# Key/value projections for the next sequence block issued as half units spread over the scan slots, with router and input-split stages re-timed

A Trainium2 kernel in raw Bass, reviewed for correctness before it was run.

## The reference

~~~python
import numpy as np
import jax
import jax.numpy as jnp
def _softmax(x, axis=-1):
    return jax.nn.softmax(x, axis=axis)
def _gelu(x):
    return jax.nn.gelu(x, approximate=True)
def _silu(x):
    return jax.nn.silu(x)
def _sigmoid(x):
    return jax.nn.sigmoid(x)
def _layernorm(x, axis=-1, eps=1e-05):
    m = jnp.mean(x, axis=axis, keepdims=True)
    v = jnp.var(x, axis=axis, keepdims=True)
    return (x - m) / jnp.sqrt(v + eps)
def _scatter_add(tgt, idx, src, axis=0):
    return tgt.at[idx].add(src)
def _segment_sum(src, seg, n):
    return jax.ops.segment_sum(src, seg, n)
kernel_name = 'mk_seq_postln_d1_jaxref_r4_426656'
def setup_inputs(seed: int=0):
    np.random.seed(seed)
    _w = jnp.asarray
    def _L0_attn_setup():
        import jax, jax.numpy as jnp
        import numpy as np
        from jax import lax
        H = 16
        MB = 16
        LR = 1.0
        ROPE_BASE = 10000.0
        LN_EPS = 1e-05
        def _rotate_half(u):
            u1, u2 = jnp.split(u, 2, axis=-1)
            return jnp.concatenate([-u2, u1], axis=-1)
        key = jax.random.key(seed)
        ks = jax.random.split(key, 4)
        B, S, D = (4, 1024, 512)
        x = jax.random.normal(ks[0], (B, S, D), dtype=jnp.float32)
        scale = 1.0 / np.sqrt(D)
        Wk = jax.random.normal(ks[1], (D, D), dtype=jnp.float32) * scale
        Wv = jax.random.normal(ks[2], (D, D), dtype=jnp.float32) * scale
        Wo = jax.random.normal(ks[3], (D, D), dtype=jnp.float32) * scale
        ln_gamma = jnp.ones((D,), dtype=jnp.float32)
        ln_beta = jnp.zeros((D,), dtype=jnp.float32)
        return {'x': x, 'Wk': Wk, 'Wv': Wv, 'Wo': Wo, 'ln_gamma': ln_gamma, 'ln_beta': ln_beta}
    _L0_attn_in = _L0_attn_setup()
    def _L0_ffn_setup():
        import jax, jax.numpy as jnp
        import numpy as np
        H = 512
        E = 8
        TOPK = 2
        I_MOE = 256
        I_SH = 1024
        def _silu_and_mul(gu):
            g, u = jnp.split(gu, 2, axis=-1)
            return jax.nn.silu(g) * u
        key = jax.random.key(seed)
        ks = jax.random.split(key, 6)
        s = lambda *sh: 1.0 / np.sqrt(sh[-2])
        hidden_states = jax.random.normal(ks[0], (2, 256, H), dtype=jnp.float32)
        w_gate = jax.random.normal(ks[1], (H, E), dtype=jnp.float32) * (1.0 / np.sqrt(H))
        w_gate_up = jax.random.normal(ks[2], (E, H, 2 * I_MOE), dtype=jnp.float32) * (1.0 / np.sqrt(H))
        w_down = jax.random.normal(ks[3], (E, I_MOE, H), dtype=jnp.float32) * (1.0 / np.sqrt(I_MOE))
        w_sh_gate_up = jax.random.normal(ks[4], (H, 2 * I_SH), dtype=jnp.float32) * (1.0 / np.sqrt(H))
        w_sh_down = jax.random.normal(ks[5], (I_SH, H), dtype=jnp.float32) * (1.0 / np.sqrt(I_SH))
        return {'hidden_states': hidden_states, 'w_gate': w_gate, 'w_gate_up': w_gate_up, 'w_down': w_down, 'w_sh_gate_up': w_sh_gate_up, 'w_sh_down': w_sh_down}
    _L0_ffn_in = _L0_ffn_setup()
    _d = {'L0_attn_x': _L0_attn_in['x'], 'L0_attn_Wk': _L0_attn_in['Wk'], 'L0_attn_Wv': _L0_attn_in['Wv'], 'L0_attn_Wo': _L0_attn_in['Wo'], 'L0_attn_ln_gamma': _L0_attn_in['ln_gamma'], 'L0_attn_ln_beta': _L0_attn_in['ln_beta'], 'L0_ffn_w_gate': _L0_ffn_in['w_gate'], 'L0_ffn_w_gate_up': _L0_ffn_in['w_gate_up'], 'L0_ffn_w_down': _L0_ffn_in['w_down'], 'L0_ffn_w_sh_gate_up': _L0_ffn_in['w_sh_gate_up'], 'L0_ffn_w_sh_down': _L0_ffn_in['w_sh_down']}
    _x0 = _d['L0_attn_x']
    _d['L0_attn_x'] = jax.random.normal(jax.random.fold_in(jax.random.key(seed), 1), (4, 512, 512), dtype=_x0.dtype)
    del _x0
    return _d
def reference(L0_attn_x, L0_attn_Wk, L0_attn_Wv, L0_attn_Wo, L0_attn_ln_gamma, L0_attn_ln_beta, L0_ffn_w_gate, L0_ffn_w_gate_up, L0_ffn_w_down, L0_ffn_w_sh_gate_up, L0_ffn_w_sh_down):
    def _L0_attn_ref(x, Wk, Wv, Wo, ln_gamma, ln_beta):
        import jax, jax.numpy as jnp
        import numpy as np
        from jax import lax
        H = 16
        MB = 16
        LR = 1.0
        ROPE_BASE = 10000.0
        LN_EPS = 1e-05
        def _rotate_half(u):
            u1, u2 = jnp.split(u, 2, axis=-1)
            return jnp.concatenate([-u2, u1], axis=-1)
        B, S, Dm = x.shape
        Dh = Dm // H
        k = (x @ Wk.T).reshape(B, S, H, Dh).transpose(0, 2, 1, 3)
        v = (x @ Wv.T).reshape(B, S, H, Dh).transpose(0, 2, 1, 3)
        inv_freq = 1.0 / ROPE_BASE ** (jnp.arange(0, Dh, 2, dtype=jnp.float32) / Dh)
        t = jnp.arange(S, dtype=jnp.float32)
        freqs = t[:, None] * inv_freq[None, :]
        emb = jnp.concatenate([freqs, freqs], axis=-1)
        cos, sin = (jnp.cos(emb), jnp.sin(emb))
        k = k * cos + _rotate_half(k) * sin
        nmb = S // MB
        k_c = k.reshape(B, H, nmb, MB, Dh).transpose(2, 0, 1, 3, 4)
        v_c = v.reshape(B, H, nmb, MB, Dh).transpose(2, 0, 1, 3, 4)
        W0 = jnp.broadcast_to(jnp.eye(Dh, dtype=x.dtype), (B, H, Dh, Dh))
        inv_n = 2.0 / (MB * Dh)
        def step(W, kv):
            kc, vc = kv
            z = jnp.einsum('bhsd,bhde->bhse', kc, W)
            grad = jnp.einsum('bhsd,bhse->bhde', kc, (z - vc) * inv_n)
            return (W - LR * grad, z)
        _, zs = lax.scan(step, W0, (k_c, v_c))
        out = zs.transpose(1, 2, 0, 3, 4).reshape(B, H, S, Dh)
        out = out.transpose(0, 2, 1, 3).reshape(B, S, Dm)
        mu = jnp.mean(out, axis=-1, keepdims=True)
        var = jnp.var(out, axis=-1, keepdims=True)
        out = (out - mu) * lax.rsqrt(var + LN_EPS) * ln_gamma + ln_beta
        return out @ Wo.T
    def _L0_ffn_ref(hidden_states, w_gate, w_gate_up, w_down, w_sh_gate_up, w_sh_down):
        import jax, jax.numpy as jnp
        import numpy as np
        H = 512
        E = 8
        TOPK = 2
        I_MOE = 256
        I_SH = 1024
        def _silu_and_mul(gu):
            g, u = jnp.split(gu, 2, axis=-1)
            return jax.nn.silu(g) * u
        orig_shape = hidden_states.shape
        x = hidden_states.reshape(-1, orig_shape[-1])
        router_logits = x @ w_gate
        probs = jax.nn.softmax(router_logits, axis=-1)
        topk_w, topk_ids = jax.lax.top_k(probs, TOPK)
        topk_w = topk_w / jnp.sum(topk_w, axis=-1, keepdims=True)
        combine = jnp.sum(topk_w[..., None] * jax.nn.one_hot(topk_ids, E, dtype=x.dtype), axis=1)
        gu = jnp.einsum('th,ehf->etf', x, w_gate_up)
        act = _silu_and_mul(gu)
        eo = jnp.einsum('eti,eih->eth', act, w_down)
        routed = jnp.einsum('te,eth->th', combine, eo)
        shared = _silu_and_mul(x @ w_sh_gate_up) @ w_sh_down
        return (routed + shared).reshape(orig_shape)
    x = L0_attn_x
    x = _layernorm(x + _L0_attn_ref(x, L0_attn_Wk, L0_attn_Wv, L0_attn_Wo, L0_attn_ln_gamma, L0_attn_ln_beta), axis=-1)
    x = _layernorm(x + _L0_ffn_ref(x, L0_ffn_w_gate, L0_ffn_w_gate_up, L0_ffn_w_down, L0_ffn_w_sh_gate_up, L0_ffn_w_sh_down), axis=-1)
    return x
_drawn_inputs = setup_inputs
def setup_inputs(seed=0):
    import zlib
    import numpy as np
    out = dict(_drawn_inputs(seed))
    spreads = {'L0_attn_ln_gamma': (1.0, 0.2), 'L0_attn_ln_beta': (0.0, 0.1)}
    factors = {}
    for name, (base, spread) in spreads.items():
        noise = np.random.default_rng([zlib.crc32(name.encode()), seed]).standard_normal(out[name].shape)
        drawn = base * np.exp(spread * noise) if base else spread * noise
        out[name] = jnp.asarray(drawn.astype(out[name].dtype))
    for name, factor in factors.items():
        out[name] = (out[name] * factor).astype(out[name].dtype)
    return out
~~~

## The kernel before

This version passed the check below.

Parts that the change does not touch are left out, as marked.

~~~python
from contextlib import ExitStack
import numpy as np
import concourse.bass as bass
from concourse import mybir
F32 = mybir.dt.float32
F32R = mybir.dt.float32r
ALU = mybir.AluOpType
ACT = mybir.ActivationFunctionType
AX = mybir.AxisListType.X
NT = 16
NB = 4
EPS = 1e-5
DRAIN = 2.3
RT = 23
SLOTS = RT * 256
class Queue:
    def __init__(self, sem):
        self.sem, self.count, self.items, self.seen = sem, 0, [], {}
    def wait(self, *tokens):
        for t in tokens:
            if t is None:
                continue
            sem, value = t
            if self.seen.get(id(sem), 0) < value:
                self.seen[id(sem)] = value
                self.items.append(("w", sem, value))
    def op(self, fn, *tokens, inc=True):
        self.wait(*tokens)
        self.items.append(("i", fn, self.sem if inc else None, 1))
# ... lines 30 to 49 left out
def program(nc, xT, xtok, wkT, wvT, woT, gam, bet, wg, wgu, wd, wsgu, wsd, cosd, sind, maskd, negid, identd, lowd, constd, upd, out):
    ctx = ExitStack()
    with ctx:
        def sem(name):
            return ctx.enter_context(nc.semaphore(name))
        def sb(stack, name, shape, dt=F32):
            return stack.enter_context(nc.sbuf_tensor(name, [128] + shape, dt))
        PE, DV, AC, PO, SP = (Queue(sem(n)) for n in ("s_pe", "s_dve", "s_act", "s_pool", "s_sp"))
        bank = [ctx.enter_context(nc.psum_tensor(f"bank{i}", [128, 512], F32)) for i in range(8)]
        x1 = sb(ctx, "x1", [NT, 512])
        ident = sb(ctx, "ident", [128])
        RAW = sb(ctx, "RAW", [2, 4096])
        GH = sb(ctx, "GH", [2, 4, 512], F32R)
        GL = sb(ctx, "GL", [2, 4, 512], F32R)
# ... lines 64 to 75 left out
        x1d = nc.dram_tensor("x1d", (2048, 512), F32, kind="Internal").ap()
        idxd = nc.dram_tensor("idxd", (SLOTS, 1), F32, kind="Internal").ap()
        yd = nc.dram_tensor("yd", (SLOTS, 512), F32, kind="Internal").ap()
        d_x1d, d_zero = [Stream(sem(f"d_x1d{k}")) for k in range(NB)], Stream(sem("d_zero"))
        items = [("sh", n) for n in range(4)] + [("ex", j) for j in range(RT)] + [("sh", n) for n in range(4)]
        eid = ctx.enter_context(nc.sbuf_tensor("eid", [128, RT], mybir.dt.int32))
# ... lines 82 to 86 left out
        DH = xh[:].rearrange("p (a k) n -> p a k n", a=2)
        DL = xl[:].rearrange("p (a k) n -> p a k n", a=2)
        def chunked(ap):
            return ap.rearrange("(k p) n -> p k n", p=128)
        def rawp(w):
            return w % 2 if w > 1 else 0
        def load(w):
            kind, n = items[w]
            p = rawp(w)
            if w in (0, 3):
                SP.wait(*scan_done[2 + p])
            else:
                before = {1: 0, 2: 1}.get(w, w - 2)
                SP.wait(*gdone_[before], *ddone_[before])
            if kind == "sh":
                SP.dma(graw[:, p, :, 0:256], chunked(wsgu[:, n * 256:n * 256 + 256]), d_raw[p])
                SP.dma(graw[:, p, :, 256:512], chunked(wsgu[:, 1024 + n * 256:1280 + n * 256]), d_raw[p])
                loaded[w] = SP.dma(draw[:, p, :, :], chunked(wsd[n * 256:n * 256 + 256, :]), d_raw[p])
            else:
                SP.wait(eid_tok[0])
                s = d_raw[p]
                s.count += 32
                def both(e):
                    v = e.value_load(eid[0:1, n:n + 1], min_val=0, max_val=7)
                    e.dma_start(graw[:, p, :, :], wgu[bass.ds(v, 1), :, :].rearrange("a (k p) n -> p (a k) n", p=128)).then_inc(s.sem, 16)
                    return e.dma_start(draw[:, p, :, :], wd[bass.ds(v, 1), :, :].rearrange("a (k p) n -> p (a k) n", p=128))
                SP.items.append(("i", both, s.sem, 16))
                loaded[w] = (s.sem, s.count)
        def split_g(w, ks=(0, 2)):
            p = w % 2
            f = (gused[w - 2],) if w >= 2 else (a_last[0],)
            out = gdone_.get(w, ())
            for k in ks:
                out += split(GH[:, p, k:k + 2, :], GL[:, p, k:k + 2, :], graw[:, rawp(w), k:k + 2, :], loaded[w], free=f)
            gdone_[w] = out
        def split_d(w):
            p = w % 2
            f = (dused[w - 2],) if w >= 2 else (a_last[0],)
            a = AC.op(lambda e: e.activation(DH[:, p, :, :], draw[:, rawp(w), :, :], ACT.Copy), loaded[w], *f)
            b = PO.op(lambda e: e.tensor_tensor(DL[:, p, :, :], draw[:, rawp(w), :, :], DH[:, p, :, :].bitcast(F32), ALU.subtract), a, loaded[w], *f)
            ddone_[w] = (a, b)
        a_last = [None]
        def split(hi, lo, src, *tokens, free=()):
            a = AC.op(lambda e: e.activation(hi, src, ACT.Copy), *tokens, *free)
            b = DV.op(lambda e: e.tensor_tensor(lo, src, hi.bitcast(F32), ALU.subtract), a, *tokens, *free)
            return a, b
        pa = ExitStack()
        size = {"late": 0, "first": 0}
        def part(stack, key, name, shape, dt=F32):
            size[key] += int(np.prod(shape))
            return sb(stack, name, shape, dt)
        WH, WL = GH, GL
        KK = RAW[:].rearrange("p a (b n) -> p a b n", b=2)
        vst1 = part(pa, "late", "vst1", [8, 256])
        r = part(pa, "late", "r", [2, 2, 512])
        OH = part(pa, "late", "OH", [4, 512], F32R)
        OL = part(pa, "late", "OL", [4, 512], F32R)
# ... lines 144 to 147 left out
        W = [part(pa, "late", "WA", [256]), part(pa, "late", "WB", [256])]
# ... lines 149 to 169 left out
        RH = part(ctx, "first", "RH", [2, 4, 256], F32R)
        RL = part(ctx, "first", "RL", [2, 4, 256], F32R)
        cst = part(ctx, "first", "cst", [8 + RT + NT])
        ups = part(ctx, "first", "ups", [256])
        pr, ex, sel, c0, c1, tot, pre = (part(ctx, "first", n, [NT, 8]) for n in ("pr", "ex", "sel", "c0", "c1", "tot", "pre"))
        cmp_ = part(ctx, "first", "cmp", [NT, 64])
        red = part(ctx, "first", "red", [3, NT])
        ce = sb(ctx, "ce", [3, 8])
        WW = sb(ctx, "WW", [2, NT])
        SI = ctx.enter_context(nc.sbuf_tensor("SI", [128, 2, NT], mybir.dt.uint32))
        idxs = sb(ctx, "idxs", [128])
        idxu = ctx.enter_context(nc.sbuf_tensor("idxu", [128, 2 * RT], mybir.dt.uint32))
# ... lines 182 to 185 left out
        XH, XL = (XH0, XH1), (XL0, XL1)
# ... lines 187 to 196 left out
        for k in range(4):
            t_wk.append(SP.dma(stage[:, 0, 512 * k:512 * k + 512], wkT[128 * k:128 * k + 128, :], d_wkk[k]))
            t_x.append(SP.dma(xr[:, k, :], xT[128 * k:128 * k + 128, 0:512], d_xk[k]))
        for k in range(4):
            t_wv.append(SP.dma(stage[:, 1, 512 * k:512 * k + 512], wvT[128 * k:128 * k + 128, :], d_wvk[k]))
        for dst, src in ((cosT, cosd), (sinT, sind), (mask, maskd), (negi, negid), (gams, gam), (bets, bet),
                         (low[:].rearrange("p a b -> p (a b)"), lowd), (wgs, chunked(wg))):
            t_c2 = SP.dma(dst[:] if dst in (cosT, sinT, mask, negi, gams, bets, wgs) else dst, src, d_c2)
        wor = x1[:, 12:16, :]
        t_wo = SP.dma(wor, chunked(woT), d_wo)
        t_mh = PO.op(lambda e: e.memset(mhalf[:], -0.5))
        t_z = PO.op(lambda e: e.memset(zero[:], 0.0))
        t_idx0 = SP.dma(idxd.rearrange("(c p) a -> c (p a)", p=SLOTS // 128), zero[:], d_zero, t_z)
        xs, ws = {}, {}
        for k in range(4):
            ws[0, k] = split(WH[:, 0, k, :], WL[:, 0, k, :], stage[:, 0, 512 * k:512 * k + 512], t_wk[k])
            xs[0, k] = split(xh[:, k, :], xl[:, k, :], xr[:, k, :], t_x[k])
        for k in range(4):
            ws[1, k] = split(WH[:, 1, k, :], WL[:, 1, k, :], stage[:, 1, 512 * k:512 * k + 512], t_wv[k])
        t_stage_free = ws[1, 3][1]
        betr = xn[:].rearrange("p (k n) -> p k n", k=4)
        DV.op(lambda e: e.memset(betr, 1.0))
        tb = (DV.sem, DV.count)
        for k in range(4):
            tbk = DV.op(lambda e, k=k: e.tensor_scalar(betr[:, k, :], betr[:, k, :], bets[:, k:k + 1], None, ALU.mult), tb, t_c2)
        t_bias, t_wos = [None], []
        def wo_bias():
            for k in range(4):
                t = PE.op(lambda e, k=k: e.matmul(bank[1][:], betr[:, k, :], wor[:, k, :], start=(k == 0), stop=(k == 3)),
                          tbk, t_wo, *free[1], inc=(k == 3))
            t_bias[0] = AC.op(lambda e: e.activation(bias[:], bank[1][:], ACT.Copy), t)
            free[1] = (t_bias[0],)
            t_wog[0] = t
        t_wog = [None]
        def wo_split(k):
            g = AC.op(lambda e: e.activation(wor[:, k, :], wor[:, k, :], ACT.Copy, scale=gams[:, k:k + 1]), t_wog[0], t_c2)
            a = AC.op(lambda e: e.activation(OH[:, k, :], wor[:, k, :], ACT.Copy), g)
            b = DV.op(lambda e: e.tensor_tensor(OL[:, k, :], wor[:, k, :], OH[:, k, :].bitcast(F32), ALU.subtract), a, g)
            t_wos.extend((a, b))
        free = {i: () for i in range(8)}
        scan_done = {}
        def products(q, u, b, ks=range(4)):
            j, hg = u % 2, u // 2
            for k in ks:
                for n, (wt, xx) in enumerate(((WH, xh), (WH, xl), (WL, xh))):
                    t = PE.op(lambda e, k=k, wt=wt, xx=xx, n=n: e.matmul(
                        bank[b][:], wt[:, j, k, hg * 128:hg * 128 + 128], xx[:, k, :], start=(k == 0 and n == 0), stop=(k == 3 and n == 2)),
                        *free[b], *ws[j, k], *xs[q, k], inc=(k == 3 and n == 2))
            return t
        def project(q, u):
            b = 4 + u % 2
            last_proj[0] = products(q, u, b)
            return arrange(q, u, b, last_proj[0])
        def arrange(q, u, b, t):
            j, hg, par = u % 2, u // 2, q % 2
            kT = KK[:, par, 0, hg * 512:hg * 512 + 512]
            kst = KK[:, par, 1, hg * 512:hg * 512 + 512]
            gone = scan_done.get(q - 2, ())
            if j == 0:
                kb, shb, tb_, f = rope_bufs[hg % 2 if q == 0 else 0]
                a = AC.op(lambda e: e.activation(kb, bank[b][:], ACT.Copy), t, *f)
                free[b] = (a,)
                def v4(ap):
                    return ap.rearrange("p (n b s) -> p n b s", n=8, b=4)
                def tab(ap):
                    v = ap[:, q * 128:q * 128 + 128].rearrange("p (n s) -> p n s", n=8)
                    return v.unsqueeze(2).to_broadcast([128, 8, 4, 16])
                p = PO.op(lambda e: e.tensor_tensor(v4(tb_), v4(kb), tab(cosT), ALU.mult), a, t_c2, *f)
                def rest():
                    s = DV.op(lambda e: e.stream_shuffle(shb, kb, [(i + 16) % 32 for i in range(32)]), a, *f)
                    s2 = (DV if q == 0 else PO).op(lambda e: e.tensor_tensor(v4(shb), v4(shb), tab(sinT), ALU.mult), s, t_c2)
                    return lambda: rest2(s2)
                def rest2(s2):
                    s3 = DV.op(lambda e: e.tensor_tensor(kT, shb, tb_, ALU.add), s2, p, t_stage_free, *gone)
                    s4 = DV.op(lambda e: e.transpose(kst, kT), s3, *gone)
                    f[:] = [s3]
                    ready[q].append(s4)
            else:
                vv = vst[par][:, :, 64 * hg:64 * hg + 64]
                def rest():
                    s = DV.op(lambda e: e.transpose(vv, bank[b][:].rearrange("p (n x) -> p n x", n=8)), t, *gone)
                    free[b] = (s,)
                    ready[q].append(s)
            return rest
        rope_bufs = [(kS[:], shuf[:], t1[:], []),
                     (zT[:], za[:].rearrange("p a b -> p (a b)"), x1f[:].rearrange("p a b -> p (a b)"), [])]
        last_proj = [None]
        ready = {q: [] for q in range(NB + 1)}
        tu = {}
        for j in range(2):
            for k in range(4):
                for u in range(j, 8, 2):
                    tu[u] = products(0, u, 4 * j + u // 2, [k])
        for u in (0, 2, 4, 6, 1, 3, 5, 7):
            more = arrange(0, u, 4 * (u % 2) + u // 2, tu[u])()
            if more:
                more()
        wtok = [None, None]
        rtok = [None, None]
        ztok = [None, None]
        for h in (0, 1):
            t = PE.op(lambda e, h=h: e.matmul(bank[2 + h][:, 0:256], ident[:], negi[:], start=True, stop=False, skip_group_check=True),
                      t_ident, t_c2, *free[2 + h])
            wtok[h] = AC.op(lambda e, h=h: e.activation(W[h][:], bank[2 + h][:, 0:256], ACT.Copy, scale=-1.0 / 256), t)
        zst_done = {}
        def scan_z(n, h):
            q, par = n // 8, (n // 8) % 2
            last = None
            for pp in range(4):
                hg, bp = 2 * h + pp // 2, pp % 2
                for g in range(4):
                    c0 = hg * 512 + (n % 8) * 64 + bp * 32
                    last = PE.op(lambda e, g=g, c0=c0, pp=pp: e.matmul(
                        bank[h][32 * g:32 * g + 32, pp * 64:pp * 64 + 64], KK[32 * g:32 * g + 32, par, 0, c0:c0 + 32],
                        W[h][32 * g:32 * g + 32, pp * 64:pp * 64 + 64], start=True, stop=True),
                        wtok[h], rtok[h], *(free[h] if n == 0 else ()), *(ready[q] if n % 8 == 0 else ()), inc=(pp == 3 and g == 3))
            ztok[h] = last
        def scan_r(n, h):
# ... lines 315 to 325 left out
        def scan_g(n, h):
            par, i = (n // 8) % 2, n // 2
            for pp in range(4):
                hg, bp = 2 * h + pp // 2, pp % 2
                for g in range(4):
                    c0 = hg * 512 + (n % 8) * 64 + bp * 32
                    last = PE.op(lambda e, g=g, c0=c0, pp=pp: e.matmul(
                        bank[2 + h][32 * g:32 * g + 32, pp * 64:pp * 64 + 64], KK[32 * g:32 * g + 32, par, 1, c0:c0 + 32],
                        r[32 * g:32 * g + 32, i % 2, n % 2, 256 * h + pp * 64:256 * h + pp * 64 + 64],
                        start=False, stop=(n == 31), skip_group_check=True),
                        rtok[h], wtok[h], inc=(pp == 3 and g == 3))
            gdone[n, h] = last
            if n < 31:
# ... lines 339 to 342 left out
        def norm_stats(src, tok, slot):
            a = DV.op(lambda e: e.bn_stats(st[:, slot, :], src), tok, mvfree.get(slot))
            b = DV.op(lambda e: e.bn_aggr(mv[:, slot, :], st[:, slot, :]), a)
            c = PO.op(lambda e: e.tensor_scalar(rstd[:, slot, 0:1], mv[:, slot, 1:2], EPS, None, ALU.add), b)
            return PO.op(lambda e: e.tensor_tensor(rstd[:, slot, 1:2], rstd[:, slot, 0:1], mhalf[:], ALU.pow), c, t_mh)
        def out_rows(i):
            par = (i // 4) % 2
# ... lines 350 to 365 left out
        def t_one(i):
            b = 6
            for g in range(4):
                t = PE.op(lambda e, g=g: e.transpose(bank[b][:, g * 128:g * 128 + 128], zT[:, g * 128:g * 128 + 128], ident[:]),
                          state["zT"], *free[b], inc=(g == 3))
            state["T1"] = t
# ... lines 372 to 377 left out
        def t_two(i):
            b = 7
            for g in range(4):
                t = PE.op(lambda e, g=g: e.transpose(bank[b][:, g * 128:g * 128 + 128], xn[:, g * 128:g * 128 + 128], ident[:]),
                          state["xn"], *free[b], inc=(g == 3))
            state["T2"] = t
# ... lines 384 to 389 left out
        def fetch_x(i):
            xtok_in[i] = SP.dma(x1[:, i, :], xtok[i * 128:i * 128 + 128, :], d_xt[i % 2], state.get(("xb", i - 2)), *(t_wos if i >= 12 else ()))
        xtok_in = {}
        def residual(i):
            state["xb", i] = PO.op(lambda e: e.tensor_tensor(x1[:, i, :], x1[:, i, :], bias[:], ALU.add), xtok_in[i], t_bias[0])
        def t_wo_(i):
            b = 7
            n = 0
            for k in range(4):
                for aa, ww in ((oh, OH), (oh, OL), (ol, OH)):
                    n += 1
                    t = PE.op(lambda e, k=k, aa=aa, ww=ww, n=n: e.matmul(bank[b][:], aa[:, k, :], ww[:, k, :], start=(n == 1), stop=(n == 12)),
                              state["oh"], state["ol"], *t_wos, *free[b], inc=(n == 12))
            state["WO"] = t
        def stats_two(i):
            a = DV.op(lambda e: e.tensor_tensor(x1[:, i, :], bank[7][:], x1[:, i, :], ALU.add), state["WO"], state["xb", i])
            free[7] = (a,)
            state["n2"] = norm_stats(x1[:, i, :], a, 1)
        def norm_two(i):
            state["x1"] = DV.op(lambda e: e.tensor_scalar(x1[:, i, :], x1[:, i, :], mv[:, 1, 0:1], rstd[:, 1, 1:2], ALU.subtract, ALU.mult),
                                state["n2"])
            x1done[i] = state["x1"]
            t_x1d[i // 4] = SP.dma(x1d[i * 128:i * 128 + 128, :], x1[:, i, :], d_x1d[i // 4], state["x1"])
        x1done, t_x1d = {}, {}
        def t_three(i):
            b = 7
            for g in range(4):
                t = PE.op(lambda e, g=g: e.transpose(bank[b][:, g * 128:g * 128 + 128], x1[:, i, g * 128:g * 128 + 128], ident[:]),
                          x1done[i], *free[b], inc=(g == 3))
            a = AC.op(lambda e: e.activation(x1f[:].rearrange("p a b -> p (a b)"), bank[b][:], ACT.Copy), t, state.get("R"))
            free[b] = (a,)
            state["x1f"] = a
        def router(i):
            b = 6
            for k in range(4):
                t = PE.op(lambda e, k=k: e.matmul(bank[b][:, 0:8], x1f[:, k, :], wgs[:, k, :], start=(k == 0), stop=(k == 3)),
                          state["x1f"], t_c2, *free[b], inc=(k == 3))
            state["R"] = t
# ... lines 428 to 432 left out
        def turn_x(i):
            b, h, c = 4 + i % 2, (i // 4) % 2, (i % 4) * 128
            for g in range(4):
                t = PE.op(lambda e, g=g: e.transpose(bank[b][:, g * 128:g * 128 + 128], x1[:, i, g * 128:g * 128 + 128], ident[:]),
                          x1done[i], *free[b], inc=(g == 3))
            free[b] = split(XH[h][:, :, c:c + 128], XL[h][:, :, c:c + 128], bank[b][:].rearrange("p (a b) -> p a b", a=4), t, free=(xfree[h], *early, *(scan_done[3] if h and i < 8 else ())))
            xtok_[i] = free[b]
        adone, ahp, acc_tok = {}, {}, {}
        sgfree = [None, None]
        lastdown = [None, None]
        turns = {"g": 0, "a": 0, "scan over": False, "A over": False}
        def act_part(bg, bu, w, cols, tg, tu, hi, lo, fr):
            a = AC.op(lambda e: e.activation(sg[:, w, 0:cols], bank[bg][:, 0:cols], ACT.Silu), tg, sgfree[w])
# ... lines 446 to 449 left out
            sgfree[w] = s[1]
            return s
        def gate_up_steps(w, q):
            p, ap, h = w % 2, turns["a"] % 2, q % 2
# ... lines 454 to 456 left out
            for fc in range(2):
                toks = []
                g2 = turns["g"] % 2
                turns["g"] += 1
                pair = ((0, 1), (2, 3))[g2] if turns["scan over"] else (4, 5)
                for half in range(2):
                    b = pair[half]
                    n = 0
                    for k in range(4):
                        c = half * 256 + fc * 128
                        for wt, xx in ((GH, XH), (GH, XL), (GL, XH)):
                            n += 1
                            t = PE.op(lambda e, b=b, k=k, c=c, wt=wt, xx=xx, n=n: e.matmul(
                                bank[b][:], wt[:, p, k, c:c + 128], xx[h][:, k, :], start=(n == 1), stop=(n == 12)),
                                *free[b], *gdone_[w], *(t2 for i in range(4 * q, 4 * q + 4) for t2 in xtok_[i]), inc=(n == 12))
                    toks.append(t)
                    if half == 0:
                        yield 2.6
                out += act_part(*pair, g2, 512, toks[0], toks[1], ah[:, ap, fc, :], al[:, ap, fc, :], (lastdown[ap],))
                adone[w, q] = out
                gused[w] = t
                if items[w][1] == 3:
                    xfree[h] = t
                yield 2.6
        def down_steps(w, q):
            p, ap = w % 2, ahp[w, q]
            for j in range(4):
                i = 4 * q + j
                b = 4 + j if turns["A over"] else 4 + j % 2
                n = 0
                for k in range(2):
                    for aa, ww in ((ah, DH), (ah, DL), (al, DH)):
                        n += 1
                        t = PE.op(lambda e, b=b, k=k, j=j, aa=aa, ww=ww, n=n: e.matmul(
                            bank[b][:], aa[:, ap, k, j * 128:j * 128 + 128], ww[:, p, k, :], start=(n == 1), stop=(n == 6)),
                            *adone[w, q], *ddone_[w], *free[b], inc=(n == 6))
                d = DV.op(lambda e, b=b, i=i: e.tensor_tensor(x1[:, i, :], bank[b][:], x1[:, i, :], ALU.add),
                          t, acc_tok.get(i), xtok_[i][1], t_x1d[i // 4])
                acc_tok[i] = d
                free[b] = (d,)
                lastdown[ap] = t
                dused[w] = t
                yield 1.3
        def gate_up(w, q):
            for _ in gate_up_steps(w, q):
                extra()
        def down(w, q):
            for _ in down_steps(w, q):
                pass
        STAGES = [(3, False, fetch_x), (3, False, out_rows), (4, False, zt), (5, True, t_one), (6, False, stats_one), (8, False, residual),
                  (7, False, norm_one), (8, True, t_two), (9, False, lo_two), (10, True, t_wo_), (11, False, stats_two),
                  (12, False, norm_two), (13, True, t_three), (15, True, router)]
        UNIT_SLOTS = (3, 4, 7, 8, 9, 11, 12, 13)
        FIRST_UNIT_SLOTS = (1, 2, 3, 4, 6, 8, 10, 12)
        later = []
        def split_x(q, k, tok):
            a = AC.op(lambda e: e.activation(xh[:, k, :], xr[:, k, :], ACT.Copy), tok, last_unit[0])
            b = (PO if q == 1 else DV).op(lambda e: e.tensor_tensor(xl[:, k, :], xr[:, k, :], xh[:, k, :].bitcast(F32), ALU.subtract), a, tok, last_unit[0])
            xs[q, k] = (a, b)
        def slot(n):
            q, loc = n // 16, n % 16
            todo = [(pe, fn, (n - d) // 4) for d, pe, fn in STAGES if (n - d) % 4 == 0 and 0 <= (n - d) // 4 < NT]
            for pe, fn, i in todo:
                if not pe:
                    fn(i)
            later[:] = [more for more in [fn() for fn in later] if more]
            if q + 1 < NB:
                if loc in (0, 1) and q:
                    if loc == 0:
                        last_unit[0] = (PE.sem, PE.count)
                    for k in (0, 1) if loc == 0 else (2, 3):
                        split_x(q + 1, k, xraw[q + 1])
                if loc == 3 and q + 2 < NB:
                    xraw[q + 2] = SP.dma(xr[:], chunked(xT[:, (q + 2) * 512:(q + 2) * 512 + 512]), d_x, *xs[q + 1, 3], *xs[q + 1, 2])
            for pe, fn, i in todo:
                if pe:
                    fn(i)
            units = FIRST_UNIT_SLOTS if q == 0 else UNIT_SLOTS
            for u in range(8):
                if q + 1 < NB and units[u] == loc:
                    later.append(project(q + 1, u))
            if n < 4:
                wo_split(n)
            if n == 48:
                load(0)
            if n == 49:
                early[:] = [(Q.sem, Q.count) for Q in (PE, DV, AC, PO)]
                a_last[0] = last_proj[0]
            if 49 <= n < 53:
                turn_x(n - 49)
            if n in (51, 52):
                split_g(0, (2 * (n - 51),))
            if n == 53:
                split_d(0)
                load(1)
            if n in (57, 58):
                split_g(1, (2 * (n - 57),))
            if n == 59:
                split_d(1)
                load(2)
            if n == 64:
                turns["scan over"] = True
                for h in (0, 1):
                    free[h], free[2 + h] = (rtok[h],), (gdone[31, h],)
                load(3)
            if n == LAST:
                ends[:] = [(Q.sem, Q.count) for Q in (PE, DV, AC, PO)]
            budget[0] += FILL.get(n, 0)
            while budget[0] > 0:
                budget[0] -= next(fill)
        def shared_01():
            yield from gate_up_steps(0, 0)
            yield from gate_up_steps(1, 0)
            yield from down_steps(0, 0)
            for i in range(4, 8):
                turn_x(i)
                yield 0.4
            yield from gate_up_steps(0, 1)
            yield from down_steps(1, 0)
            split_g(2)
            yield from gate_up_steps(1, 1)
            yield from down_steps(0, 1)
            split_d(2)
            split_g(3)
            yield from gate_up_steps(2, 0)
            yield from down_steps(1, 1)
            split_d(3)
            yield from gate_up_steps(2, 1)
            yield from down_steps(2, 0)
            yield from gate_up_steps(3, 0)
            yield from down_steps(2, 1)
            yield from gate_up_steps(3, 1)
        FILL = {54: 2.6, 55: 2.6, 56: 2.6, 57: 2.6, 59: 2.6, 61: 2.6, 63: 2.6}
        FILL.update({n: DRAIN for n in range(64, 76)})
        budget = [0.0]
        fill = shared_01()
        LAST = 4 * NT + 11
        ends = []
        last_unit = [None]
        xraw = {1: SP.dma(xr[:], chunked(xT[:, 512:1024]), d_x, *(t for k in range(4) for t in xs[0, k]))}
        wo_bias()
        last_unit[0] = tu[7]
        for k in range(4):
            split_x(1, k, xraw[1])
        for n in range(LAST + 1):
            step, half = n // 2, n % 2
            if step < 32:
                if half == 0:
                    for h in (0, 1):
                        scan_z(step, h)
                        scan_r(step, h)
                else:
                    for h in (0, 1):
                        scan_g(step, h)
            slot(n)
        turns["A over"] = True
        d_xg = [Stream(sem("d_xg0")), Stream(sem("d_xg1"))]
        d_ya = [Stream(sem("d_ya0")), Stream(sem("d_ya1"))]
        d_out, d_idx, d_scat = (Stream(sem(n)) for n in ("d_out", "d_idx", "d_scat"))
        for Q in (DV, AC, PO, SP):
            Q.wait(*ends)
        t_c3 = SP.dma(cst[:], constd, d_c2)
        t_c3 = SP.dma(ups[:], upd, d_c2)
        wtoks = {}
        def bc(ap):
            return ap.unsqueeze(2).to_broadcast([128, NT, 8])
        def routing():
            a = DV.op(lambda e: e.tensor_reduce(red[:, 0, :], logits[:], AX, ALU.max))
            a = DV.op(lambda e: e.tensor_tensor(pr[:], logits[:], bc(red[:, 0, :]), ALU.subtract), a)
            a = AC.op(lambda e: e.activation(ex[:], pr[:], ACT.Exp), a)
            yield 0
            a = DV.op(lambda e: e.tensor_reduce(red[:, 1, :], ex[:], AX, ALU.add), a)
            a = DV.op(lambda e: e.reciprocal(red[:, 2, :], red[:, 1, :]), a)
            a = DV.op(lambda e: e.tensor_tensor(pr[:], ex[:], bc(red[:, 2, :]), ALU.mult), a)
            other = pr[:].unsqueeze(2).to_broadcast([128, NT, 8, 8])
            own = pr[:].unsqueeze(3).to_broadcast([128, NT, 8, 8])
            c4 = cmp_[:].rearrange("p t (a b) -> p t a b", a=8)
            b = DV.op(lambda e: e.tensor_tensor(c4, other, own, ALU.is_equal), a)
            yield 0
            lw = low[:].rearrange("p a b -> p (a b)").unsqueeze(1).to_broadcast([128, NT, 64])
            b = DV.op(lambda e: e.tensor_tensor(cmp_[:], cmp_[:], lw, ALU.mult), b)
            yield 0
            b = DV.op(lambda e: e.tensor_reduce(c0[:], c4, AX, ALU.add), b)
            yield 0
# ... lines 641 to 651 left out
            yield 1
            tp = PE.op(lambda e: e.matmul(bank[6][:, 0:128], ups[:, 0:128], sel[:].rearrange("p t e -> p (t e)"), start=True, stop=True), s, t_c3, *free[6])
            t2 = PE.op(lambda e: e.matmul(bank[7][:, 0:128], ups[:, 128:256], sel[:].rearrange("p t e -> p (t e)"), start=True, stop=True), s, t_c3, *free[7])
            t = DV.op(lambda e: e.tensor_copy(tot[:], bank[7][:, 0:128].rearrange("p (t e) -> p t e", e=8)), t2)
            tp = DV.op(lambda e: e.tensor_copy(pre[:], bank[6][:, 0:128].rearrange("p (t e) -> p t e", e=8)), tp)
# ... lines 657 to 659 left out
            for d in (1, 2, 4, 8):
                x = DV.op(lambda e, cur=cur, nxt=nxt, d=d: e.tensor_copy(nxt[:, 0:d, :], cur[:, 0:d, :]), cc)
                cc = DV.op(lambda e, cur=cur, nxt=nxt, d=d: e.tensor_tensor(nxt[:, d:NT, :], cur[:, d:NT, :], cur[:, 0:NT - d, :], ALU.add), x, cc)
                cur, nxt = nxt, (c0 if nxt is c1 else c1)
            incl, spare = cur, nxt
            v = cmp_[:].rearrange("p t a -> p (t a)")
            c = DV.op(lambda e: e.tensor_tensor(v[:, 0:64].rearrange("p (a b) -> p a b", a=8),
                                                incl[:, NT - 1, :].unsqueeze(2).to_broadcast([128, 8, 8]),
                                                cst[:, 0:8].unsqueeze(1).to_broadcast([128, 8, 8]), ALU.is_gt), cc, t_c3)
            c = DV.op(lambda e: e.tensor_reduce(ce[:, 0, :], v[:, 0:64].rearrange("p (a b) -> p a b", a=8), AX, ALU.add), c)
            cur, nxt = 0, 1
            for d in (1, 2, 4):
                x = DV.op(lambda e, cur=cur, nxt=nxt, d=d: e.tensor_copy(ce[:, nxt, 0:d], ce[:, cur, 0:d]), c)
                c = DV.op(lambda e, cur=cur, nxt=nxt, d=d: e.tensor_tensor(ce[:, nxt, d:8], ce[:, cur, d:8], ce[:, cur, 0:8 - d], ALU.add), x, c)
                cur, nxt = nxt, (2 if nxt == 1 else 1)
            up, other_ = cur, nxt
            v2 = v[:, 64:64 + 8 * RT].rearrange("p (a b) -> p a b", b=8)
# ... lines 677 to 685 left out
            x = DV.op(lambda e: e.tensor_tensor(incl[:], incl[:], pre[:], ALU.add), x, tp)
            x = DV.op(lambda e: e.tensor_tensor(incl[:], incl[:], ce[:, other_, :].unsqueeze(1).to_broadcast([128, NT, 8]), ALU.add), x)
            m1 = DV.op(lambda e: e.tensor_tensor(sel[:], sel[:], ex[:], ALU.subtract), m0, t, t2)
            yield 0
# ... lines 690 to 698 left out
            PO.wait(a, t_idx0, t_c3)
            for i in range(NT):
                for j in range(2):
                    d_scat.count += 16
                    PO.items.append(("i", lambda e, i=i, j=j: e.indirect_dma_start(
                        idxd, bass.IndirectOffsetOnAxis(ap=SI[:, j, i:i + 1], axis=0), cst[:, 8 + RT + i:9 + RT + i], None), d_scat.sem, 16))
            ti = SP.dma(idxs[0:2 * RT, :], idxd.rearrange("(c p) a -> c (p a)", p=128), d_idx, (d_scat.sem, d_scat.count), eid_tok[0])
            wtoks["idxs"] = ti
            yield 99
            t = PE.op(lambda e: e.transpose(bank[7][:, 0:2 * RT], idxs[0:2 * RT, :], ident[0:2 * RT, 0:2 * RT]), ti, *free[7])
            wtoks["idx"] = DV.op(lambda e: e.tensor_copy(idxu[:], bank[7][:, 0:2 * RT]), t)
            free[7] = (wtoks["idx"],)
# ... lines 711 to 714 left out
        def gather(j):
            PO.wait(wtoks["idx"], *t_x1d.values(), xgfree[j % 2])
            s = d_xg[j % 2]
            for h in range(2):
                s.count += 16
                PO.items.append(("i", lambda e, h=h: e.indirect_dma_start(
                    xg[:, j % 2, h, :], None, x1d, bass.IndirectOffsetOnAxis(ap=idxu[:, 2 * j + h:2 * j + h + 1], axis=0)), s.sem, 16))
            gtok[j] = (s.sem, s.count)
        route = routing()
        pull, pause = [True], [0]
        def extra():
            if pause[0]:
                pause[0] -= 1
            elif pull[0]:
                steps = next(route, None)
                pull[0], pause[0] = steps is not None, steps or 0
        for _ in fill:
            extra()
# ... lines 733 to 740 left out
        def turn_r(j):
            p = j % 2
            toks = []
            for h in range(2):
                b = 4 + h
                for g in range(4):
                    t = PE.op(lambda e, g=g, h=h, b=b: e.transpose(bank[b][:, g * 128:g * 128 + 128], xg[:, p, h, g * 128:g * 128 + 128], ident[:]),
                              gtok[j], *free[b], inc=(g == 3))
                free[b] = split(RH[:, p, :, h * 128:h * 128 + 128], RL[:, p, :, h * 128:h * 128 + 128],
# ... lines 750 to 756 left out
        def gate_up_r(j):
# ... lines 758 to 760 left out
            for fc in range(2):
                toks = []
                for half in range(2):
                    b = 2 * fc + half
                    n = 0
                    for k in range(4):
                        c = half * 256 + fc * 128
                        for wt, xx in ((GH, RH), (GH, RL), (GL, RH)):
                            n += 1
                            t = PE.op(lambda e, b=b, k=k, c=c, wt=wt, xx=xx, n=n: e.matmul(
                                bank[b][:, 0:256], wt[:, pw, k, c:c + 128], xx[:, p, k, :], start=(n == 1), stop=(n == 12)),
                                *free[b], *gdone_[w], *rdone_[j], inc=(n == 12))
# ... lines 773 to 888 left out
def constants():
# ... lines 890 to 898 left out
    low = np.tile((np.arange(8)[None, :] < np.arange(8)[:, None]).astype(np.float32).reshape(1, 64), (128, 1))
    return {"cos": np.tile(cos, (4, 1)), "sin": np.tile(sin, (4, 1)), "mask": mask, "negi": negi,
            "ident": np.eye(128, dtype=np.float32), "low": low,
            "const": np.concatenate([np.tile(256.0 * np.arange(8), (128, 1)), np.tile(np.arange(RT), (128, 1)),
                                     np.arange(NT)[None, :] * 128 + rows[:, None]], 1).astype(np.float32),
            "up": np.concatenate([(rows[:, None] < rows[None, :]), np.ones((128, 128))], 1).astype(np.float32)}
def kernel(**inputs):
# ... lines 906 to 923 left out
    for name, a in arrays:
        a = np.ascontiguousarray(a)
        given[f"in_{name}"] = a
        args.append(nc.dram_tensor(f"in_{name}", a.shape, mybir.dt.from_np(a.dtype), kind="ExternalInput").ap())
    args.append(nc.dram_tensor("out_x", (2048, 512), F32, kind="ExternalOutput").ap())
# ... lines 929 to 932 left out
~~~

## The change

The projection of the next 512-token block was issued as eight whole units of twelve matmuls each, which crowded some slots of the scan loop. The new version cuts each unit into two halves of six matmuls (`(0, 1)` and `(2, 3)` of the contraction) and deals sixteen halves over the slots through `HALVES`. The first two input chunks of the following block are split one slot earlier, at `loc == 15`. The router moves one slot later, and its last call is pulled into a loop that ends one slot sooner.

~~~diff
--- before.py
+++ after.py
@@ -242,12 +242,8 @@
                     t = PE.op(lambda e, k=k, wt=wt, xx=xx, n=n: e.matmul(
                         bank[b][:], wt[:, j, k, hg * 128:hg * 128 + 128], xx[:, k, :], start=(k == 0 and n == 0), stop=(k == 3 and n == 2)),
                         *free[b], *ws[j, k], *xs[q, k], inc=(k == 3 and n == 2))
             return t
-        def project(q, u):
-            b = 4 + u % 2
-            last_proj[0] = products(q, u, b)
-            return arrange(q, u, b, last_proj[0])
         def arrange(q, u, b, t):
             j, hg, par = u % 2, u // 2, q % 2
             kT = KK[:, par, 0, hg * 512:hg * 512 + 512]
             kst = KK[:, par, 1, hg * 512:hg * 512 + 512]
@@ -504,40 +500,46 @@
             for _ in down_steps(w, q):
                 pass
         STAGES = [(3, False, fetch_x), (3, False, out_rows), (4, False, zt), (5, True, t_one), (6, False, stats_one), (8, False, residual),
                   (7, False, norm_one), (8, True, t_two), (9, False, lo_two), (10, True, t_wo_), (11, False, stats_two),
-                  (12, False, norm_two), (13, True, t_three), (15, True, router)]
-        UNIT_SLOTS = (3, 4, 7, 8, 9, 11, 12, 13)
-        FIRST_UNIT_SLOTS = (1, 2, 3, 4, 6, 8, 10, 12)
+                  (12, False, norm_two), (13, True, t_three), (16, True, router)]
+        HALVES = (0, 1, 1, 2, 1, 1, 1, 1, 1, 1, 1, 2, 1, 1, 1, 0)
         later = []
         def split_x(q, k, tok):
             a = AC.op(lambda e: e.activation(xh[:, k, :], xr[:, k, :], ACT.Copy), tok, last_unit[0])
             b = (PO if q == 1 else DV).op(lambda e: e.tensor_tensor(xl[:, k, :], xr[:, k, :], xh[:, k, :].bitcast(F32), ALU.subtract), a, tok, last_unit[0])
             xs[q, k] = (a, b)
         def slot(n):
             q, loc = n // 16, n % 16
-            todo = [(pe, fn, (n - d) // 4) for d, pe, fn in STAGES if (n - d) % 4 == 0 and 0 <= (n - d) // 4 < NT]
+            todo = [(pe, fn, (n - d) // 4) for d, pe, fn in STAGES
+                    if (n - d) % 4 == 0 and 0 <= (n - d) // 4 < (NT - 1 if fn is router else NT)]
+            if n == LAST:
+                todo.append((True, router, NT - 1))
             for pe, fn, i in todo:
                 if not pe:
                     fn(i)
             later[:] = [more for more in [fn() for fn in later] if more]
             if q + 1 < NB:
-                if loc in (0, 1) and q:
-                    if loc == 0:
-                        last_unit[0] = (PE.sem, PE.count)
-                    for k in (0, 1) if loc == 0 else (2, 3):
+                if loc == 0 and q:
+                    for k in (2, 3):
                         split_x(q + 1, k, xraw[q + 1])
                 if loc == 3 and q + 2 < NB:
                     xraw[q + 2] = SP.dma(xr[:], chunked(xT[:, (q + 2) * 512:(q + 2) * 512 + 512]), d_x, *xs[q + 1, 3], *xs[q + 1, 2])
             for pe, fn, i in todo:
                 if pe:
                     fn(i)
-            units = FIRST_UNIT_SLOTS if q == 0 else UNIT_SLOTS
-            for u in range(8):
-                if q + 1 < NB and units[u] == loc:
-                    later.append(project(q + 1, u))
-            if n < 4:
-                wo_split(n)
+            if q + 1 < NB:
+                for _ in range(HALVES[loc]):
+                    halves[0] += 1
+                    u, second = divmod(halves[0] - 1, 2)
+                    u %= 8
+                    last_proj[0] = products(q + 1, u, 4 + u % 2, (2, 3) if second else (0, 1))
+                    if second:
+                        later.append(arrange(q + 1, u, 4 + u % 2, last_proj[0]))
+            if loc == 15 and q + 2 < NB:
+                last_unit[0] = last_proj[0]
+                for k in (0, 1):
+                    split_x(q + 2, k, xraw[q + 2])
             if n == 48:
                 load(0)
             if n == 49:
                 early[:] = [(Q.sem, Q.count) for Q in (PE, DV, AC, PO)]
@@ -589,11 +591,11 @@
         FILL = {54: 2.6, 55: 2.6, 56: 2.6, 57: 2.6, 59: 2.6, 61: 2.6, 63: 2.6}
         FILL.update({n: DRAIN for n in range(64, 76)})
         budget = [0.0]
         fill = shared_01()
-        LAST = 4 * NT + 11
+        LAST = 4 * NT + 10
         ends = []
-        last_unit = [None]
+        last_unit, halves = [None], [0]
         xraw = {1: SP.dma(xr[:], chunked(xT[:, 512:1024]), d_x, *(t for k in range(4) for t in xs[0, k]))}
         wo_bias()
         last_unit[0] = tu[7]
         for k in range(4):
~~~

## The check

The check is the build for the chip, then a run in the instruction-level simulator with its race detector on. The run must end, and the outputs must be finite and agree with the reference within bounds. The ways it can end:

A. it passes
B. a data race: two accesses to the same memory (SBUF, PSUM or DRAM) that nothing orders, a PSUM bank conflict among them
C. a semaphore race: a wait that different increments can meet, or an increment or clear that is not ordered with a wait and can change what the wait sees
D. deadlock or hang: instructions wait on each other for ever, whether the build finds the cycle, the simulator stops, or the run times out
E. NaN or inf turns up in an output or on the way
F. wrong values: finite, but they differ from the reference by more than the check allows
G. a read of memory that was never written or still holds another tile's data, or an access out of bounds
H. the build refuses the kernel: no space, an operand or instruction that the hardware rules do not allow, or a check of the builder such as low-precision accumulation
I. the chip stops the program with an error

## The review, before the run

**Half-unit count and order.** `HALVES` sums to 16, so each block issues u = 0..7, first half then second. By slot:
- u0 in slots 1 and 2; u1 twice in slot 3; u2 in 4 and 5; u3 in 6 and 7.
- u4 in 8 and 9; u5 in 10 and 11; u6 in 11 and 12; u7 in 13 and 14.

`halves[0]` carries across blocks and `u %= 8` brings it back. Safe.

**Banks 4 and 5.** A group stays open between its halves. `start` fires only at k = 0, n = 0, and the next unit uses the other bank. By the Trainium skill's PSUM page, another start in the same bank would clear the `has_written` bits of the open sum, and none intervenes. Odd units set `free[5]` inside `rest()`, one slot after the second half:
- u1 is released in slot 4, and u3 starts in slot 6.
- u5 is released in slot 12, and u7 starts in slot 13.

Safe. `turn_x` uses these banks only from n = 49, after the last projection.

**Rope buffers.** `f[:] = [s3]` is set two slots after an even unit's second half, so at slots 4, 7, 11 and 14. The next arranges come at 5, 9, 12 and 2 of the next block. Safe.

**`ready`.** u6 appends in slot 14 and u7 in slot 15. Both precede `scan_z` at the next multiple of 16.

**Input split.** At `loc == 15`, `last_unit[0] = last_proj[0]` is the token of u7's second half, which increments. Chunks 0 and 1 are therefore overwritten only after every reader. Chunks 2 and 3 follow at `loc == 0` under the same token. `xraw[q + 2]` was issued at `loc == 3`. Safe.

**Router and end.**
- `router(i)` at 16+4i precedes `t_three(i+1)` at 17+4i, which waits on `state.get("R")`.
- `router(14)` runs at 72, `t_three(15)` at 73 and `router(15)` at `LAST` = 74, before `ends` is taken.
- Fill left over from slot 75 is drained by `for _ in fill`.

**Wo preparation: least trust.** The hunk that replaces the unit loop also deletes `if n < 4:` / `wo_split(n)`. Nothing in the diff puts this call elsewhere. After `wo_bias()` the code still goes straight to `split_x(1, k, xraw[1])`. A second call hidden in unchanged code is not credible. `wo_split` scales `wor` in place by `gams`, so a second call would have scaled twice in the version that passed.

`wo_split` is the only shown writer of `OH[:, k, :]` and `OL[:, k, :]`, and the only place that extends `t_wos`. Both tensors have their own 4 × 512 allocations in `pa`. The tensors that may share their space later, such as `RH`, are filled only after the scan.

At n = 10, `t_wo_(0)` issues twelve matmuls over `((oh, OH), (oh, OL), (ol, OH))`. Its `*t_wos` is an empty list, so nothing blocks and there is no deadlock. The moving operand was never written and holds the simulator's NaN fill. `bank[7]` becomes NaN, and `stats_two` adds it into `x1[:, 0, :]`. From there it reaches `bn_stats`, the layer norm, `x1d` and the router.

**Side effects of the empty `t_wos`.**
- `fetch_x(12..15)` overwrites `wor` without these tokens. It still waits on `("xb", i - 2)`, which follows `t_bias`, which follows the bias matmuls that read `wor`. No race.
- `betr` shares `xn`. `norm_one` depends on statistics of a PE transpose issued after those matmuls, so that order holds too.

The fault is a read of unwritten SBUF. Such bytes are NaN in the simulator, so the first symptom should be a non-finite matmul result. An explicit unwritten-read report is the main alternative.

A 2%, B 3%, C 1%, D 2%, E 60%, F 3%, G 27%, H 1%, I 1%

Forecast: E

## The result

The version read memory that it had not written, or went out of bounds.

~~~text
RuntimeError: Attempt to read data for sbuf tensor OH (id: 24) accessed memory that's uninitialized
~~~

## The repair

A later version passed the same check. Against the failing version:

~~~diff
--- before.py
+++ after.py
@@ -533,18 +533,20 @@
                     u, second = divmod(halves[0] - 1, 2)
                     u %= 8
                     last_proj[0] = products(q + 1, u, 4 + u % 2, (2, 3) if second else (0, 1))
                     if second:
                         later.append(arrange(q + 1, u, 4 + u % 2, last_proj[0]))
             if loc == 15 and q + 2 < NB:
                 last_unit[0] = last_proj[0]
                 for k in (0, 1):
                     split_x(q + 2, k, xraw[q + 2])
+            if n < 4:
+                wo_split(n)
             if n == 48:
                 load(0)
             if n == 49:
                 early[:] = [(Q.sem, Q.count) for Q in (PE, DV, AC, PO)]
                 a_last[0] = last_proj[0]
             if 49 <= n < 53:
                 turn_x(n - 49)
             if n in (51, 52):
                 split_g(0, (2 * (n - 51),))
~~~

## Why

**The lines at fault.** The hunk that replaces the whole-unit loop also removes the two lines under it:

`if n < 4:` / `wo_split(n)`

The replacement adds the half-unit loop and the `loc == 15` split, and does not put the call back. In the printed code this was the only call of `wo_split`.

`wo_split(k)` has three jobs:
- It scales `wor[:, k, :]` by `gams`.
- It writes `OH[:, k, :]` and then `OL[:, k, :]`.
- It appends both tokens with `t_wos.extend((a, b))`.

Called at n = 0 to 3, it covered all four values of k and left eight tokens in `t_wos`.

**How the message comes about.** `OH` is allocated with `OH = part(pa, "late", "OH", [4, 512], F32R)`, and no printed line outside `wo_split` writes it. In `STAGES` the entry `(10, True, t_wo_)` fires when n − 10 is a multiple of 4, so the first trip is `t_wo_(0)` at n = 10.

Its first matmul has k = 0 and the pair `(oh, OH)`, so it reads `OH[:, 0, :]`. The waits passed to `PE.op` are `state["oh"], state["ol"], *t_wos, *free[b]`. With `t_wos` empty, no wait concerns `OH`. The matmul is therefore not held for `OH`, and the simulator refuses the read: "Attempt to read data for sbuf tensor OH (id: 24) accessed memory that's uninitialized". That the message names `OH` and not `OL` fits, since `(oh, OH)` comes before `(oh, OL)`.

An empty token list is why the fault is not a deadlock. `Queue.wait` loops over the tokens it is given, and with none it adds no wait.

**The repair.** It restores `if n < 4:` and `wo_split(n)` inside `slot`, after the half-unit loop and the `loc == 15` block. The latter cannot run at n < 4.

Each call waits on `t_wog[0]`, which `wo_bias()` sets before the slot loop, and on `t_c2`. By the end of n = 3 all four chunks of `OH` and `OL` have been issued and `t_wos` holds eight tokens. When `t_wo_(0)` is built at n = 10, `*t_wos` expands to those tokens, so the read is both initialised and ordered.

This cures the fault and does not merely silence the check. A memset of both `OH` and `OL` to zero, ordered before these matmuls, would have left neither unwritten while giving a zero Wo product. The restored call also brings back the scaling by gamma and the tokens that `fetch_x` waits on for i ≥ 12.

**What has nothing to do with it.** The repair touches nothing else. `HALVES`, the removal of `project`, the earlier split under `loc == 15`, the router at 16, its last call at `LAST` and the new value of `LAST` all stand in the version that passed.

**What is not settled.** The printed message does not give the instruction or the slot; n = 10 comes from counting `STAGES`. Nor does it show what the outputs would have been if the read had been let through; that was not run.

## On a chip

The harm would be real: with nothing having written `OH` or `OL`, the Wo matmuls would multiply by whatever bytes those SBUF areas held. Nothing in the printed code makes those bytes the scaled Wo, and nothing there would report a wrong attention output. This rests on the code; what SBUF holds at that point on a chip is not shown, and no chip run is shown.

## The review in hindsight

The review named the cause and chose another letter. It found the deleted `wo_split(n)`, saw that `t_wos` stays empty, and counted the first use to `t_wo_(0)` at n = 10. It also wrote "The fault is a read of unwritten SBUF", which is case G.

The step that went wrong is the next sentence: "Such bytes are NaN in the simulator, so the first symptom should be a non-finite matmul result." It assumed that the simulator would let the matmul read the NaN fill and complain only about the result. The run shows that the read itself is refused, before a non-finite result is reported.

The code could not decide between the two, since that is a property of the checker. But the check lists a read of never-written memory as a case of its own, and a read comes before its result. The review gave G 27% and called it the main alternative.

The passing repair agrees with its findings that the half-unit count, banks 4 and 5, the rope buffers, the input split and the router order were safe.

## What to carry to other kernels

When a hunk replaces a block, read every removed line and ask where its work is done now, above all for short calls that sit beside the replaced block but belong to another job. For a removed call, list the buffers it wrote and the tokens it published, and find another writer for each. A token list that is filled as a side effect and expanded as `*tokens` adds no wait at all when the filler is gone, so the consumer can run without its producer instead of hanging on it. The simulator can report a read of unwritten SBUF at the read itself, before any NaN shows.
